# A change to a kernel

A Trainium2 kernel in Tile. Each change is traced through the code before it is run; then its result is given, and at the end why.

## The kernel

This version passes the check below. Parts that the changes do not touch are left out, as marked.

~~~python
from contextlib import ExitStack
import concourse.bass as bass
import concourse.tile as tile
from concourse import mybir
from concourse._compat import with_exitstack
F32 = mybir.dt.float32
AF = mybir.ActivationFunctionType
ALU = mybir.AluOpType
AX = mybir.AxisListType
PSUM = bass.MemoryType.PSUM
P = 128
KT = 2
TB = 512
NCH = TB // P
TA = 256
NCA = TA // P
EPS = 1e-5
C_ID, C_CAUS, C_MEAN, C_NH, C_HM, C_HM2, C_WIN, C_END = 0, 128, 256, 384, 512, 520, 536, 792
V_C = 0
V_A = 4
VA = {"bq": 0, "bk": 2, "bo": 4, "g1": 6, "b1": 8, "g2": 10, "b2": 12, "bf1": 14, "bf2": 22}
VA_N = 24
V_F = V_A + 3 * VA_N
VF = {"lg": 0, "lb": 2, "b1a": 4, "b1g": 10, "b2": 16}
VF_N = 18
V_END = V_F + 2 * VF_N
HID_CH = [114] * 5 + [112]
@with_exitstack
def block_kernel(ctx: ExitStack, tc: tile.TileContext, t: dict, out: bass.AP):
    nc = tc.nc
    x_in = t["x"]
    B, S, D = x_in.shape
    NB = S // TB
    LA = t["Wq"].shape[0]
    DFF = t["W1"].shape[2]
    NF = DFF // P
    LF = t["wqkv"].shape[0]
    INNER = t["wo"].shape[1]
    HID = t["w2"].shape[1]
    NH = 8
    HD = 17
    const = ctx.enter_context(tc.tile_pool(name="const", bufs=1))
    xres = ctx.enter_context(tc.tile_pool(name="xres", bufs=B * NB))
    cst = const.tile([P, C_END], F32, name="cst")
    nc.sync.dma_start(cst, t["consts"])
    vec = const.tile([P, V_END], F32, name="vec")
    nc.sync.dma_start(vec, t["vecs"])
    ident = cst[:, C_ID : C_ID + P]
    caus = cst[:, C_CAUS : C_CAUS + P]
    mean_w = cst[:, C_MEAN : C_MEAN + P]
    nhalf = cst[:, C_NH : C_NH + P]
    hmask = cst[:, C_HM : C_HM + 8]
    hm2 = cst[:, C_HM2 : C_HM2 + 16]
    win = cst[:, C_WIN : C_WIN + 256]
    eps_t = const.tile([P, 1], F32, name="eps_t")
    nc.gpsimd.memset(eps_t, EPS)
    mhalf = const.tile([P, 16], F32, name="mhalf")
    nc.gpsimd.memset(mhalf, -0.5)
    mod = const.tile([P, 6, KT, B], F32, name="mod")
    omt = const.tile([P, LA, 8, 2, 8], F32, name="omt")
    bvb = const.tile([P, LA, D], F32, name="bvb")
    nc.gpsimd.dma_start(bvb, t["bv"].partition_broadcast(P))
    nc.scalar.preload_act_table_set("natural_log_exp_and_others")
    def in_turns(ahead, a, b):
        for _ in range(ahead):
            next(a, None)
        live = [a, b]
        while live:
            live = [g for g in live if next(g, live) is not live]
    def pipelined(chains, lag):
        chains, live = iter(chains), []
        while True:
# ... lines 73 to 78 left out
            for e in list(live):
                e[1] += 1
                if next(e[0], live) is live:
                    live.remove(e)
    def layer_norm(src, dst, gain, bias, psum_tile, work, rpool):
        n = src.shape[2]
        def mean_of(v, name):
            m = psum_tile(name)[:, :n]
            for kt in range(KT):
                nc.tensor.matmul(m, mean_w, v[:, kt, :], start=(kt == 0), stop=(kt == KT - 1))
            return m
        mean = mean_of(src, "mean")
        d = work.tile([P, KT, n], F32, tag="w4", name="ln_d")
        nc.vector.tensor_tensor(d, src, mean.unsqueeze(1).to_broadcast([P, KT, n]), ALU.subtract)
        sq = work.tile([P, KT, n], F32, tag="w4", name="ln_sq")
        nc.scalar.activation(sq, d, AF.Square)
        yield
        var = mean_of(sq, "var")
        rs = rpool.tile([P, n], F32, tag="rs", name="ln_rs")
        nc.scalar.activation(rs, var, AF.Ln, bias=eps_t)
        nc.scalar.activation(rs, rs, AF.Exp, scale=-0.5)
        nc.vector.tensor_tensor(d, d, rs.unsqueeze(1).to_broadcast([P, KT, n]), ALU.mult)
        for kt in range(KT):
            nc.vector.tensor_scalar(dst[kt], d[:, kt, :], gain(kt), bias(kt), ALU.mult, ALU.add)
    xT = {}
    with ExitStack() as c1:
        wp = c1.enter_context(tc.tile_pool(name="wA", bufs=1))
        psum = c1.enter_context(tc.tile_pool(name="psA", bufs=1, space=PSUM))
        def mm_tile(name):
            return psum.tile([P, TB], F32, tag="mm", name=name, bufs=2)
        def sm_tile(name):
            return psum.tile([P, 16 * HD], F32, tag="sm", name=name, bufs=2)
        with tc.tile_pool(name="pro", bufs=1) as pro:
            wmod = pro.tile([P, KT, 6 * D], F32, name="wmod")
            nc.scalar.dma_start(wmod, t["wmod"].rearrange("(k p) n -> p k n", p=P))
            om_rep = pro.tile([P, LA, 8], F32, name="om_rep")
            for h in range(8):
                nc.gpsimd.dma_start(om_rep[16 * h : 16 * h + 16], t["omega"].rearrange("l d m -> d l m"))
            W = {}
            for l in range(LA):
                for n, (name, kts, width) in enumerate(
                    (("Wq", KT, D), ("Wk", KT, D), ("Wv", KT, D), ("Wo", KT, D), ("W1", KT, DFF), ("W2", NF, D))
                ):
                    w = wp.tile([P, kts, width], F32, name=f"{name}{l}")
                    (nc.sync if n % 2 else nc.scalar).dma_start(
                        w, t[name][l].rearrange("(k p) n -> p k n", p=P)
                    )
                    W[name, l] = w
            cv = vec[:, V_C : V_C + KT * B]
            sg = pro.tile([P, KT * B], F32, name="sg")
            nc.scalar.activation(sg, cv, AF.Exp, scale=-1.0)
            nc.vector.tensor_scalar(sg, sg, 1.0, None, ALU.add)
            nc.vector.reciprocal(sg, sg)
            nc.vector.tensor_tensor(sg, sg, cv, ALU.mult)
            pm = mm_tile("pm")
            for m in range(6 * KT):
# ... lines 135 to 145 left out
            for i in (2, 5):
                sgn = pro.tile([P, KT, B], F32, name=f"sgn{i}")
                nc.vector.tensor_scalar(sgn, mod[:, i], 0.0, 2.0, ALU.is_ge, ALU.mult)
                nc.vector.tensor_scalar(sgn, sgn, -1.0, None, ALU.add)
                neg = pro.tile([P, KT, B], F32, name=f"neg{i}")
                nc.vector.tensor_scalar(neg, mod[:, i], -1.0, None, ALU.mult)
                nc.vector.tensor_tensor(neg, neg, mod[:, i], ALU.max)
                nc.vector.tensor_scalar(neg, neg, 0.25, None, ALU.max)
                nc.vector.tensor_tensor(mod[:, i], sgn, neg, ALU.mult)
            for l in range(LA):
                nc.vector.tensor_tensor(
                    omt[:, l].rearrange("p h s m -> p (h s) m"),
                    om_rep[:, l, :].unsqueeze(1).to_broadcast([P, 16, 8]),
                    hm2.unsqueeze(2).to_broadcast([P, 16, 8]),
                    ALU.mult,
                )
        hp = c1.enter_context(tc.tile_pool(name="hA", bufs=4))
        work = c1.enter_context(tc.tile_pool(name="workA", bufs=5))
        rp = c1.enter_context(tc.tile_pool(name="rA", bufs=2))
        fp = c1.enter_context(tc.tile_pool(name="featA", bufs=2))
        sp = c1.enter_context(tc.tile_pool(name="smallA", bufs=2))
        def load_block(b, n):
            xin = work.tile([P, NCA, D], F32, tag="w4", name="xin")
            nc.sync.dma_start(
                xin, x_in[b, n * TA : (n + 1) * TA, :].rearrange("(c p) d -> p c d", p=P)
            )
            at = n * TA % TB
            if at == 0:
                xT[b, n * TA // TB] = xres.tile([P, KT, TB], F32, tag="x", name=f"x_{b}_{n}")
            xt = xT[b, n * TA // TB][:, :, at : at + TA]
            tp = mm_tile("xtp").rearrange("p (k c) -> p k c", k=KT)
            for kt in range(KT):
                for c in range(NCA):
                    nc.tensor.transpose(
                        tp[:, kt, c * P : (c + 1) * P], xin[:, c, kt * P : (kt + 1) * P], ident
                    )
            nc.scalar.copy(xt, tp)
            return xt
        state = {}
        def favor_layer(b, n, l, h):
            va = V_A + l * VA_N
            def v(name, i=0):
                return vec[:, va + VA[name] + i : va + VA[name] + i + 1]
            om = omt[:, l].rearrange("p h s m -> p (h s m)")
            xs, xq = {}, {}
            for wn, bn in (("Wq", "bq"), ("Wk", "bk")):
                pq = mm_tile("pq").rearrange("p (g c) -> p g c", g=KT)
                for g in range(KT):
                    for kt in range(KT):
                        nc.tensor.matmul(
                            pq[:, g, :],
                            W[wn, l][:, kt, g * P : (g + 1) * P],
# ... lines 198 to 201 left out
                xs[wn] = fp.tile([P, KT, TA], F32, tag=f"xs{wn}", name="xs")
                for g in range(KT):
                    nc.vector.tensor_scalar(xs[wn][:, g, :], pq[:, g, :], v(bn, g), 0.5, ALU.add, ALU.mult)
                xq[wn] = fp.tile([P, KT, TA], F32, tag=f"xq{wn}", name="xq")
                nc.scalar.activation(xq[wn], xs[wn], AF.Square)
            yield
            feat = []
            for wn in ("Wq", "Wk"):
                pu = mm_tile("pu").rearrange("p (g c) -> p g c", g=KT)
                for g in range(KT):
                    nc.tensor.matmul(pu[:, g, :], om, xs[wn][:, g, :], start=True, stop=False)
                    nc.tensor.matmul(pu[:, g, :], nhalf, xq[wn][:, g, :], start=False, stop=True)
                ft = fp.tile([P, KT, TA], F32, tag=f"f{wn}", name="ft")
                nc.scalar.activation(ft, pu, AF.Exp)
                feat.append(ft)
            qf, kf = feat
            pk = mm_tile("pk").rearrange("p (c g f) -> p c g f", c=NCA, g=KT)
            for c in range(NCA):
                for g in range(KT):
                    cs = slice(c * P, (c + 1) * P)
                    nc.tensor.matmul(pk[:, c, g, :], xs["Wk"][:, g, cs], om, start=True, stop=False)
                    nc.tensor.matmul(pk[:, c, g, :], xq["Wk"][:, g, cs], nhalf, start=False, stop=True)
            ktm = fp.tile([P, NCA, KT, P], F32, tag="ktm", name="ktm")
            nc.scalar.activation(ktm, pk, AF.Exp)
            yield
            aT = fp.tile([P, KT, TA], F32, tag="aT", name="aT", bufs=1)
            for c in range(NCA):
                cs = slice(c * P, (c + 1) * P)
                pv = sm_tile("pv")
                for kt in range(KT):
                    nc.tensor.matmul(
                        pv[:, :D], h[:, kt, cs], W["Wv", l][:, kt, :], start=(kt == 0), stop=(kt == KT - 1)
                    )
                va_t = sp.tile([P, 16, HD], F32, tag="vaug", name="vaug", bufs=3)
                nc.gpsimd.memset(va_t[:, :, 16:17], 1.0)
                nc.vector.tensor_tensor(
                    va_t[:, :, :16],
                    pv[:, :D].rearrange("p (h d) -> p h d", h=16),
                    bvb[:, l, :].rearrange("p (h d) -> p h d", h=16),
                    ALU.add,
                )
                vflat = va_t.rearrange("p h d -> p (h d)")
                att = []
                for g in range(KT):
                    qe = sp.tile([P, 8, P], F32, tag="qe", name="qe")
                    nc.gpsimd.tensor_tensor(
                        qe,
                        qf[:, g, cs].unsqueeze(1).to_broadcast([P, 8, P]),
                        hmask.unsqueeze(2).to_broadcast([P, 8, P]),
                        ALU.mult,
                    )
                    for hh in range(2):
                        sc = psum.tile([P, 4, P], F32, tag="sc", name="sc", bufs=2)
                        nc.tensor.matmul(
                            sc, kf[:, g, cs], qe[:, 4 * hh : 4 * hh + 4, :], start=True, stop=True
                        )
                        am = sp.tile([P, 4, P], F32, tag="att", name="att", bufs=5)
                        nc.vector.tensor_tensor(
                            am, sc, caus.unsqueeze(1).to_broadcast([P, 4, P]), ALU.mult
                        )
                        att.append(am)
                    yield
                st = state.get((b, l))
                nd = sm_tile("nd").rearrange("p (h d) -> p h d", h=16)
                for g in range(KT):
                    if st is not None:
                        nc.tensor.matmul(
                            nd[:, 8 * g : 8 * g + 8, :].rearrange("p h d -> p (h d)"),
                            qf[:, g, cs],
                            st[:, g * 8 * HD : (g + 1) * 8 * HD],
                            start=True,
                            stop=False,
                        )
                    for j in range(8):
                        hd = 8 * g + j
                        nc.tensor.matmul(
                            nd[:, hd, :],
                            att[hd // 4][:, hd % 4, :],
                            va_t[:, hd, :],
                            start=st is None,
                            stop=(st is None or j == 7),
                        )
                if (n + 1) * TA < S or c < NCA - 1:
                    su = sm_tile("su")
                    for g in range(KT):
                        gs = slice(g * 8 * HD, (g + 1) * 8 * HD)
                        nc.tensor.matmul(su[:, gs], ktm[:, c, g, :], vflat[:, gs], start=True, stop=True)
                    new = sp.tile([P, 16 * HD], F32, tag=f"st{b}{l}", name="st")
                    nc.vector.tensor_tensor(
                        new.rearrange("p (g h d) -> p g h d", g=KT, h=8),
                        su.rearrange("p (g h d) -> p g h d", g=KT, h=8),
                        hmask.unsqueeze(1).unsqueeze(3).to_broadcast([P, KT, 8, HD]),
                        ALU.mult,
                    )
                    if st is not None:
                        nc.vector.tensor_tensor(new, new, st, ALU.add)
                    state[b, l] = new
                rd = sp.tile([P, 16], F32, tag="rd", name="rd")
                nc.vector.tensor_scalar(rd.unsqueeze(2), nd[:, :, 16:17], 16e-6, None, ALU.add)
                nc.vector.reciprocal(rd, rd)
                a = sp.tile([P, D], F32, tag="a", name="a")
                nc.vector.tensor_tensor(
                    a.rearrange("p (h d) -> p h d", h=16),
                    nd[:, :, :16],
                    rd.unsqueeze(2).to_broadcast([P, 16, 16]),
                    ALU.mult,
                )
                yield
                pt = sm_tile("pt")
                for kt in range(KT):
                    nc.tensor.transpose(pt[:, kt * P : (kt + 1) * P], a[:, kt * P : (kt + 1) * P], ident)
                nc.scalar.copy(aT[:, :, cs], pt[:, : KT * P].rearrange("p (k c) -> p k c", k=KT))
            yield
            s = work.tile([P, KT, TA], F32, tag="w4", name="s1")
            po = mm_tile("po").rearrange("p (m c) -> p m c", m=KT)
            for m in range(KT):
                for kt in range(KT):
                    nc.tensor.matmul(
                        po[:, m, :],
                        W["Wo", l][:, kt, m * P : (m + 1) * P],
                        aT[:, kt, :],
                        start=(kt == 0),
                        stop=(kt == KT - 1),
                    )
            for m in range(KT):
                nc.vector.scalar_tensor_tensor(
                    s[:, m, :], po[:, m, :], v("bo", m), h[:, m, :], ALU.add, ALU.add
                )
            yield
            h1 = hp.tile([P, KT, TA], F32, tag="h1", name="h1", bufs=3)
            yield from layer_norm(
                s, [h1[:, 0, :], h1[:, 1, :]], lambda k: v("g1", k), lambda k: v("b1", k), mm_tile, work, rp
            )
            yield
            acc = [psum.tile([P, TA], F32, tag="acc", name=f"acc{m}", bufs=2) for m in range(KT)]
            fr = {}
            for f in range(NF + 1):
                if f < NF:
                    pf = psum.tile([P, TA], F32, tag="sc", name="pf", bufs=2)
                    for kt in range(KT):
                        nc.tensor.matmul(
                            pf,
                            W["W1", l][:, kt, f * P : (f + 1) * P],
                            h1[:, kt, :],
                            start=(kt == 0),
                            stop=(kt == KT - 1),
                        )
                    fr[f] = fp.tile([P, TA], F32, tag="fr", name="fr", bufs=3)
                    nc.scalar.activation(fr[f], pf, AF.Relu, bias=v("bf1", f))
                if f > 0:
                    for m in range(KT):
                        nc.tensor.matmul(
                            acc[m],
                            W["W2", l][:, f - 1, m * P : (m + 1) * P],
                            fr[f - 1],
                            start=(f == 1),
                            stop=(f == NF),
                        )
                if f % 2:
                    yield
            s = work.tile([P, KT, TA], F32, tag="w4", name="s2")
            for m in range(KT):
                nc.vector.scalar_tensor_tensor(
                    s[:, m, :], acc[m], v("bf2", m), h1[:, m, :], ALU.add, ALU.add
                )
            yield
            h2 = hp.tile([P, KT, TA], F32, tag="h", name="h2")
            yield from layer_norm(
                s, [h2[:, 0, :], h2[:, 1, :]], lambda k: v("g2", k), lambda k: v("b2", k), mm_tile, work, rp
            )
            return h2
        def favor_stack(b):
            for n in range(S // TA):
                xt = load_block(b, n)
                yield
                h = hp.tile([P, KT, TA], F32, tag="h", name="h0")
                yield from layer_norm(
                    xt,
                    [h[:, 0, :], h[:, 1, :]],
                    lambda k: mod[:, 1, k, b : b + 1],
                    lambda k: mod[:, 0, k, b : b + 1],
                    mm_tile,
                    work,
                    rp,
                )
                yield
                for l in range(LA):
                    h = yield from favor_layer(b, n, l, h)
                    yield
                for kt in range(KT):
                    nc.vector.scalar_tensor_tensor(
                        xt[:, kt, :], h[:, kt, :], mod[:, 2, kt, b : b + 1], xt[:, kt, :], ALU.mult, ALU.add
                    )
        in_turns(9, favor_stack(0), favor_stack(1))
    with ExitStack() as c2:
        strm = c2.enter_context(tc.tile_pool(name="strm", bufs=B * NB + 1))
        hnp = c2.enter_context(tc.tile_pool(name="hn", bufs=2))
        wp = c2.enter_context(tc.tile_pool(name="wF", bufs=1))
        work = c2.enter_context(tc.tile_pool(name="workF", bufs=8))
        rp = c2.enter_context(tc.tile_pool(name="rF", bufs=2))
        ap_ = c2.enter_context(tc.tile_pool(name="attF", bufs=2))
        psum = c2.enter_context(tc.tile_pool(name="psF", bufs=1, space=PSUM))
        def mm2(name):
            return psum.tile([P, TB], F32, tag="mm", name=name, bufs=3)
        def new_stream(b, n, before):
            s = strm.tile([P, 2 * TB + 1], F32, tag="s", name=f"s_{b}_{n}")
            if before is None:
                nc.gpsimd.memset(s[:, TB : TB + 1], 0.0)
            else:
                nc.gpsimd.tensor_copy(s[:, TB : TB + 1], before[:, 2 * TB : 2 * TB + 1])
            return s
        def rows(s):
            return [s[:, :TB], s[:, TB + 1 :]]
        cur = {}
        def enter(b, n):
            s = new_stream(b, n, cur.get((b, n - 1)))
            cur[b, n] = s
            yield from layer_norm(
                xT[b, n],
                rows(s),
                lambda k: mod[:, 4, k, b : b + 1],
                lambda k: mod[:, 3, k, b : b + 1],
                mm2,
                work,
                rp,
            )
        pipelined([enter(b, n) for n in range(NB) for b in range(B)], 1)
        for l in range(LF):
            vf = V_F + l * VF_N
            def v(name, i=0, rows_=P, vf=vf):
                return vec[:rows_, vf + VF[name] + i : vf + VF[name] + i + 1]
            wqkv = wp.tile([P, KT, 3 * INNER], F32, tag="wqkv", name="wqkv")
            nc.sync.dma_start(wqkv, t["wqkv"][l].rearrange("(k p) n -> p k n", p=P))
            wo = wp.tile([P, INNER // P, D], F32, tag="wo", name="wo")
            nc.scalar.dma_start(wo, t["wo"][l].rearrange("(k p) n -> p k n", p=P))
            rc = wp.tile([P, S // P, 2, 64], F32, tag="rc", name="rc")
            nc.sync.dma_start(rc, t["rope_c"])
            rsn = wp.tile([P, S // P, 2, 64], F32, tag="rsn", name="rsn")
            nc.scalar.dma_start(rsn, t["rope_s"])
            qks = wp.tile([P, 2, 64], F32, tag="qks", name="qks")
            nc.gpsimd.dma_start(qks[:, 0, :], t["q_scale"][l].partition_broadcast(P))
            nc.gpsimd.dma_start(qks[:, 1, :], t["k_scale"][l].partition_broadcast(P))
            w1 = wp.tile([P, KT, 2 * HID], F32, tag="w1", name="w1")
            nc.sync.dma_start(w1, t["w1"][l].rearrange("(k p) n -> p k n", p=P))
            w2 = wp.tile([HID_CH[0], len(HID_CH), D], F32, tag="w2", name="w2")
# ... lines 447 to 463 left out
            def attn_tile(b, n, c):
                s = cur[b, n]
                ti = n * NCH + c
                qk = work.tile([P, 2, NH, 64], F32, tag="w4", name="qk")
                vt = ap_.tile([P, INNER], F32, tag="v", name="vt", bufs=3)
# ... lines 469 to 482 left out
                sq = work.tile([P, 2 * NH, 64], F32, tag="w4", name="sq")
                nc.scalar.activation(sq, qk.rearrange("p i h d -> p (i h) d"), AF.Square)
                ss = ap_.tile([P, 2 * NH], F32, tag="ss", name="ss")
# ... lines 486 to 488 left out
                rot = work.tile([P, 2, NH, 64], F32, tag="w4", name="rot")
# ... lines 490 to 504 left out
                qT = ap_.tile([P, NH // 2, P], F32, tag="qT", name="qT")
                kT = ap_.tile([P, NH // 2, P], F32, tag="kT", name="kT", bufs=3)
                for i, dst in ((0, qT), (1, kT)):
                    tp = psum.tile([P, TB], F32, tag="tr", name="tp", bufs=2)
# ... lines 509 to 524 left out
                mx = ap_.tile([P, NH], F32, tag="mx", name="mx")
                sm = ap_.tile([P, NH], F32, tag="sum", name="sum")
                av = psum.tile([P, NH, 64], F32, tag="av", name="av", bufs=1)
                probs = []
                for hg in range(2):
                    pm = work.tile([P, 4, nj * P], F32, tag="w4", name="pm")
                    probs.append(pm)
                    sp_ = psum.tile([P, 2, TB], F32, tag="sim", name="sim", bufs=1)
# ... lines 533 to 569 left out
                for hg in range(2):
                    pm = probs[hg]
                    for h2 in range(2):
                        hd0 = 4 * hg + 2 * h2
                        tp = psum.tile([P, TB], F32, tag="tr", name="ptp", bufs=2)
# ... lines 575 to 580 left out
                        pT = ap_.tile([P, TB], F32, tag="pT", name="pT", bufs=3)
# ... lines 582 to 599 left out
                ot = ap_.tile([P, INNER], F32, tag="ot", name="ot")
# ... lines 601 to 607 left out
                tp = psum.tile([P, TB], F32, tag="tr", name="otp", bufs=2)
                for k in range(INNER // P):
                    nc.tensor.transpose(tp[:, k * P : (k + 1) * P], ot[:, k * P : (k + 1) * P], ident)
                oT = ap_.tile([P, TB], F32, tag="oT", name="oT")
# ... lines 612 to 631 left out
            def mlp_block(b, n):
                y = mid[b, n]
                hb = hnp.tile([P, KT, TB], F32, tag="hn", name="hn")
# ... lines 635 to 644 left out
                acc = psum.tile([P, KT, TB], F32, tag="sim", name="acc", bufs=1)
                ge = {}
                for f in range(len(HID_CH) + 1):
                    if f < len(HID_CH):
                        w, o = HID_CH[f], f * HID_CH[0]
                        pg = psum.tile([P, TB], F32, tag="tr", name="pg", bufs=2)
# ... lines 651 to 660 left out
                        ge[f] = ap_.tile([HID_CH[0], TB], F32, tag="pT", name="ge", bufs=3)
# ... lines 662 to 665 left out
                    if f > 0:
                        w = HID_CH[f - 1]
                        for m in range(KT):
                            nc.tensor.matmul(
                                acc[:, m, :],
                                w2[:w, f - 1, m * P : (m + 1) * P],
                                ge[f - 1][:w, :],
                                start=(f == 1),
                                stop=(f == len(HID_CH)),
                            )
                    yield
                last = l == LF - 1
                if not last:
                    z = new_stream(b, n, nxt.get((b, n - 1)))
                    zr = rows(z)
                else:
                    z = work.tile([P, KT, TB], F32, tag="w4", name="z")
                    zr = [z[:, 0, :], z[:, 1, :]]
                for m in range(KT):
                    nc.vector.scalar_tensor_tensor(
                        zr[m], acc[:, m, :], v("b2", m), rows(y)[m], ALU.add, ALU.add
                    )
                nxt[b, n] = z
                if last:
                    for m in range(KT):
                        nc.vector.scalar_tensor_tensor(
                            zr[m], zr[m], mod[:, 5, m, b : b + 1], xT[b, n][:, m, :], ALU.mult, ALU.add
                        )
                    res = work.tile([P, NCH, D], F32, tag="w4", name="res")
                    for c2_ in range(NCH // 2):
                        tp = psum.tile([P, 2, D], F32, tag="tr", name="ztp", bufs=2)
                        for u in range(2):
                            c = 2 * c2_ + u
                            for m in range(KT):
                                nc.tensor.transpose(
                                    tp[:, u, m * P : (m + 1) * P], zr[m][:, c * P : (c + 1) * P], ident
                                )
                        nc.scalar.copy(res[:, 2 * c2_ : 2 * c2_ + 2, :], tp)
                    nc.sync.dma_start(
                        out[b, n * TB : (n + 1) * TB, :].rearrange("(c p) d -> p c d", p=P), res
                    )
            pipelined([mlp_block(b, n) for b in range(B) for n in range(NB)], 6)
            cur = nxt
_PLAIN = {
    "x": "L0_attn_x",
    "Wq": "L0_attn_Wq",
    "Wk": "L0_attn_Wk",
    "Wv": "L0_attn_Wv",
    "Wo": "L0_attn_Wo",
    "W1": "L0_attn_W1",
# ... lines 716 to 725 left out
}
def _consts():
    import numpy as np
    c = np.zeros((P, C_END), np.float32)
# ... lines 730 to 739 left out
    return c
def _rope(S, dh=64, window=128):
    import numpy as np
    f = np.float32
# ... lines 744 to 757 left out
    return out
def _vecs(inp):
    import numpy as np
    v = np.zeros((P, V_END), np.float32)
    def put(col, a, width=P):
        for k in range(0, len(a), width):
            part = a[k : k + width]
            v[: len(part), col + k // width] = part
    c = inp["L0_c"]
    for kt in range(KT):
# ... lines 768 to 786 left out
def kernel(**inputs):
# ... lines 788 to 796 left out
    args = {
        k: nc.dram_tensor(f"in_{k}_dram", a.shape, mybir.dt.from_np(a.dtype), kind="ExternalInput").ap()
# ... lines 799 to 801 left out
    out = nc.dram_tensor("out_0_dram", shape, F32, kind="ExternalOutput").ap()
# ... lines 803 to 807 left out
~~~

## The check

Each version is built for the chip and then run in the instruction-level simulator with its race detector on. The run must end, and the outputs must be finite and agree with the reference within bounds. A version can fail by a data race, a semaphore race, a deadlock, NaN or inf, wrong values, a read of memory that it has not written, or a refusal by the build. The simulator fills memory that was never written with NaN and refuses most reads of bytes that still belong to an earlier tile. Tile gives a tile its slot at its first write; tiles of one tag take their slots in the order in which the code first writes them, while other ready work may be reordered; a deadlock over slots is found when the kernel is built.

## Change 1, to the kernel above

~~~diff
--- before.py
+++ after.py
@@ -38,7 +38,6 @@
     INNER = t["wo"].shape[1]
     HID = t["w2"].shape[1]
     NH = 8
-    HD = 17
     const = ctx.enter_context(tc.tile_pool(name="const", bufs=1))
     xres = ctx.enter_context(tc.tile_pool(name="xres", bufs=B * NB))
     cst = const.tile([P, C_END], F32, name="cst")
@@ -106,8 +105,6 @@
         psum = c1.enter_context(tc.tile_pool(name="psA", bufs=1, space=PSUM))
         def mm_tile(name):
             return psum.tile([P, TB], F32, tag="mm", name=name, bufs=2)
-        def sm_tile(name):
-            return psum.tile([P, 16 * HD], F32, tag="sm", name=name, bufs=2)
         with tc.tile_pool(name="pro", bufs=1) as pro:
             wmod = pro.tile([P, KT, 6 * D], F32, name="wmod")
             nc.scalar.dma_start(wmod, t["wmod"].rearrange("(k p) n -> p k n", p=P))
@@ -182,6 +179,17 @@
             nc.scalar.copy(xt, tp)
             return xt
         state = {}
+        zsum = {}
+        zeros = rp.tile([P, TA], F32, tag="zeros", name="zeros", bufs=1)
+        nc.gpsimd.memset(zeros, 0.0)
+        par = rp.tile([P, 2], F32, tag="par", name="par", bufs=1)
+        nc.vector.tensor_reduce(par, hmask.rearrange("p (i q) -> p q i", q=2), AX.X, ALU.add)
+        vpads = [
+            rp.tile([P, NCA, 8, 4, 16], F32, tag=f"vp{i}", name=f"vp{i}", bufs=1) for i in range(3)
+        ]
+        for vp in vpads:
+            nc.gpsimd.memset(vp, 0.0)
+        turn = [0]
         def favor_layer(b, n, l, h):
             va = V_A + l * VA_N
             def v(name, i=0):
@@ -215,102 +223,146 @@
                 nc.scalar.activation(ft, pu, AF.Exp)
                 feat.append(ft)
             qf, kf = feat
-            pk = mm_tile("pk").rearrange("p (c g f) -> p c g f", c=NCA, g=KT)
+            qe = sp.tile([P, KT, 2, TA], F32, tag="qe", name="qe")
+            for q in range(2):
+                nc.vector.tensor_scalar(qe[:, :, q, :], qf, par[:, q : q + 1], None, ALU.mult)
+            pv = mm_tile("pv").rearrange("p (c d) -> p c d", c=NCA)
+            for c in range(NCA):
+                for kt in range(KT):
+                    nc.tensor.matmul(
+                        pv[:, c, :],
+                        h[:, kt, c * P : (c + 1) * P],
+                        W["Wv", l][:, kt, :],
+                        start=(kt == 0),
+                        stop=(kt == KT - 1),
+                    )
+            vp = vpads[turn[0] % len(vpads)]
+            turn[0] += 1
+            for c in range(NCA):
+                nc.vector.tensor_tensor(
+                    vp[:, c, :, 0::3, :],
+                    pv[:, c, :].rearrange("p (i q d) -> p i q d", q=2, d=16),
+                    bvb[:, l, :].rearrange("p (i q d) -> p i q d", q=2, d=16),
+                    ALU.add,
+                )
+            yield
+            z = fp.tile([P, KT, TA], F32, tag=f"z{b}{l}", name="z")
+            zb = zsum.get((b, l))
+            for g in range(KT):
+                nc.vector.tensor_tensor_scan(
+                    z[:, g, :],
+                    kf[:, g, :],
+                    zeros,
+                    0.0 if zb is None else zb[:, g, TA - 1 : TA],
+                    ALU.add,
+                    ALU.add,
+                )
+            zsum[b, l] = z
+            qz = fp.tile([P, KT, TA], F32, tag="qz", name="qz")
+            nc.gpsimd.tensor_tensor(qz, qf, z, ALU.mult)
+            tk = mm_tile("tk").rearrange("p (c g f) -> p c g f", c=NCA, g=KT)
             for c in range(NCA):
                 for g in range(KT):
-                    cs = slice(c * P, (c + 1) * P)
-                    nc.tensor.matmul(pk[:, c, g, :], xs["Wk"][:, g, cs], om, start=True, stop=False)
-                    nc.tensor.matmul(pk[:, c, g, :], xq["Wk"][:, g, cs], nhalf, start=False, stop=True)
+                    nc.tensor.transpose(tk[:, c, g, :], kf[:, g, c * P : (c + 1) * P], ident)
             ktm = fp.tile([P, NCA, KT, P], F32, tag="ktm", name="ktm")
-            nc.scalar.activation(ktm, pk, AF.Exp)
+            nc.scalar.copy(ktm, tk)
+            def scores(c):
+                cs = slice(c * P, (c + 1) * P)
+                scs = [psum.tile([P, KT, 2, P], F32, tag="sc", name="sc", bufs=4) for _ in range(4)]
+                for g in range(KT):
+                    for i in range(4):
+                        rs_ = slice(32 * i, 32 * i + 32)
+                        nc.tensor.matmul(
+                            scs[i][:, g], kf[rs_, g, cs], qe[rs_, g, :, cs], start=True, stop=True
+                        )
+                out_ = []
+                for i in range(4):
+                    am = sp.tile([P, 2 * KT, P], F32, tag="att", name="att", bufs=8)
+                    nc.vector.tensor_tensor(
+                        am,
+                        scs[i].rearrange("p g q c -> p (g q) c"),
+                        caus.unsqueeze(1).to_broadcast([P, 2 * KT, P]),
+                        ALU.mult,
+                    )
+                    out_.append(am)
+                return out_
+            att = [scores(0)]
             yield
-            aT = fp.tile([P, KT, TA], F32, tag="aT", name="aT", bufs=1)
+            su = mm_tile("su").rearrange("p (c g f) -> p c g f", c=NCA, g=KT)
+            for c in range(NCA):
+                for g in range(KT):
+                    nc.tensor.matmul(
+                        su[:, c, g, :],
+                        ktm[:, c, g, :],
+                        vp[:, c, 4 * g : 4 * g + 4, 0::3, :],
+                        start=True,
+                        stop=True,
+                    )
+            sm = sp.tile([P, NCA, KT, P], F32, tag="sum", name="sum")
+            nc.vector.tensor_tensor(
+                sm.rearrange("p c g (h d) -> p (c g) h d", h=8),
+                su.rearrange("p c g (h d) -> p (c g) h d", h=8),
+                hmask.unsqueeze(1).unsqueeze(3).to_broadcast([P, NCA * KT, 8, 16]),
+                ALU.mult,
+            )
+            states = [state.get((b, l))]
+            for c in range(NCA):
+                if states[c] is None:
+                    states.append(sm[:, c])
+                else:
+                    new = sp.tile([P, KT, P], F32, tag=f"st{b}{l}", name="st", bufs=3)
+                    nc.gpsimd.tensor_tensor(new, states[c], sm[:, c], ALU.add)
+                    states.append(new)
+            state[b, l] = states[NCA]
+            att.append(scores(1))
+            den = mm_tile("den")[:, : NCA * 16].rearrange("p (c h) -> p c h", c=NCA)
+            for c in range(NCA):
+                for g in range(KT):
+                    nc.tensor.matmul(
+                        den[:, c, 8 * g : 8 * g + 8],
+                        qz[:, g, c * P : (c + 1) * P],
+                        hmask,
+                        start=True,
+                        stop=True,
+                    )
+            rd = sp.tile([P, NCA, 16], F32, tag="rd", name="rd")
+            nc.vector.tensor_scalar(rd, den, 16e-6, None, ALU.add)
+            nc.vector.reciprocal(rd, rd)
+            rr = sp.tile([P, NCA * KT, P], F32, tag="rr", name="rr")
+            nc.vector.tensor_copy(
+                rr.rearrange("p a (h d) -> p (a h) d", d=16),
+                rd.rearrange("p c h -> p (c h)").unsqueeze(2).to_broadcast([P, NCA * 16, 16]),
+            )
+            yield
+            nd = psum.tile([P, KT, TA], F32, tag="nd", name="nd", bufs=1)
             for c in range(NCA):
                 cs = slice(c * P, (c + 1) * P)
-                pv = sm_tile("pv")
-                for kt in range(KT):
-                    nc.tensor.matmul(
-                        pv[:, :D], h[:, kt, cs], W["Wv", l][:, kt, :], start=(kt == 0), stop=(kt == KT - 1)
-                    )
-                va_t = sp.tile([P, 16, HD], F32, tag="vaug", name="vaug", bufs=3)
-                nc.gpsimd.memset(va_t[:, :, 16:17], 1.0)
-                nc.vector.tensor_tensor(
-                    va_t[:, :, :16],
-                    pv[:, :D].rearrange("p (h d) -> p h d", h=16),
-                    bvb[:, l, :].rearrange("p (h d) -> p h d", h=16),
-                    ALU.add,
-                )
-                vflat = va_t.rearrange("p h d -> p (h d)")
-                att = []
-                for g in range(KT):
-                    qe = sp.tile([P, 8, P], F32, tag="qe", name="qe")
-                    nc.gpsimd.tensor_tensor(
-                        qe,
-                        qf[:, g, cs].unsqueeze(1).to_broadcast([P, 8, P]),
-                        hmask.unsqueeze(2).to_broadcast([P, 8, P]),
-                        ALU.mult,
-                    )
-                    for hh in range(2):
-                        sc = psum.tile([P, 4, P], F32, tag="sc", name="sc", bufs=2)
-                        nc.tensor.matmul(
-                            sc, kf[:, g, cs], qe[:, 4 * hh : 4 * hh + 4, :], start=True, stop=True
-                        )
-                        am = sp.tile([P, 4, P], F32, tag="att", name="att", bufs=5)
-                        nc.vector.tensor_tensor(
-                            am, sc, caus.unsqueeze(1).to_broadcast([P, 4, P]), ALU.mult
-                        )
-                        att.append(am)
-                    yield
-                st = state.get((b, l))
-                nd = sm_tile("nd").rearrange("p (h d) -> p h d", h=16)
+                st = states[c]
                 for g in range(KT):
                     if st is not None:
                         nc.tensor.matmul(
-                            nd[:, 8 * g : 8 * g + 8, :].rearrange("p h d -> p (h d)"),
-                            qf[:, g, cs],
-                            st[:, g * 8 * HD : (g + 1) * 8 * HD],
-                            start=True,
-                            stop=False,
-                        )
-                    for j in range(8):
-                        hd = 8 * g + j
-                        nc.tensor.matmul(
-                            nd[:, hd, :],
-                            att[hd // 4][:, hd % 4, :],
-                            va_t[:, hd, :],
-                            start=st is None,
-                            stop=(st is None or j == 7),
-                        )
-                if (n + 1) * TA < S or c < NCA - 1:
-                    su = sm_tile("su")
-                    for g in range(KT):
-                        gs = slice(g * 8 * HD, (g + 1) * 8 * HD)
-                        nc.tensor.matmul(su[:, gs], ktm[:, c, g, :], vflat[:, gs], start=True, stop=True)
-                    new = sp.tile([P, 16 * HD], F32, tag=f"st{b}{l}", name="st")
-                    nc.vector.tensor_tensor(
-                        new.rearrange("p (g h d) -> p g h d", g=KT, h=8),
-                        su.rearrange("p (g h d) -> p g h d", g=KT, h=8),
-                        hmask.unsqueeze(1).unsqueeze(3).to_broadcast([P, KT, 8, HD]),
-                        ALU.mult,
-                    )
-                    if st is not None:
-                        nc.vector.tensor_tensor(new, new, st, ALU.add)
-                    state[b, l] = new
-                rd = sp.tile([P, 16], F32, tag="rd", name="rd")
-                nc.vector.tensor_scalar(rd.unsqueeze(2), nd[:, :, 16:17], 16e-6, None, ALU.add)
-                nc.vector.reciprocal(rd, rd)
-                a = sp.tile([P, D], F32, tag="a", name="a")
-                nc.vector.tensor_tensor(
-                    a.rearrange("p (h d) -> p h d", h=16),
-                    nd[:, :, :16],
-                    rd.unsqueeze(2).to_broadcast([P, 16, 16]),
-                    ALU.mult,
-                )
-                yield
-                pt = sm_tile("pt")
-                for kt in range(KT):
-                    nc.tensor.transpose(pt[:, kt * P : (kt + 1) * P], a[:, kt * P : (kt + 1) * P], ident)
-                nc.scalar.copy(aT[:, :, cs], pt[:, : KT * P].rearrange("p (k c) -> p k c", k=KT))
+                            nd[:, g, cs], st[:, g, :], qf[:, g, cs], start=True, stop=False,
+                            skip_group_check=True,
+                        )
+                    for q in range(2):
+                        for i in range(4):
+                            nc.tensor.matmul(
+                                nd[32 * i : 32 * i + 32, g, cs],
+                                vp[:, c, 4 * g + i, 2 * q : 2 * q + 2, :],
+                                att[c][i][:, 2 * g + q, :],
+                                start=(st is None and q == 0),
+                                stop=(q == 1),
+                                skip_group_check=True,
+                                tile_position=(0, 32 * i),
+                            )
+            rt = mm_tile("rt").rearrange("p (g c) -> p g c", g=KT)
+            for c in range(NCA):
+                for g in range(KT):
+                    nc.tensor.transpose(rt[:, g, c * P : (c + 1) * P], rr[:, c * KT + g, :], ident)
+            rb = fp.tile([P, KT, TA], F32, tag="rb", name="rb")
+            nc.scalar.copy(rb, rt)
+            aT = fp.tile([P, KT, TA], F32, tag="aT", name="aT", bufs=1)
+            nc.vector.tensor_tensor(aT, nd, rb, ALU.mult)
             yield
             s = work.tile([P, KT, TA], F32, tag="w4", name="s1")
             po = mm_tile("po").rearrange("p (m c) -> p m c", m=KT)
@@ -333,11 +385,11 @@
                 s, [h1[:, 0, :], h1[:, 1, :]], lambda k: v("g1", k), lambda k: v("b1", k), mm_tile, work, rp
             )
             yield
-            acc = [psum.tile([P, TA], F32, tag="acc", name=f"acc{m}", bufs=2) for m in range(KT)]
+            acc = psum.tile([P, KT, TA], F32, tag="acc", name="acc", bufs=1)
             fr = {}
             for f in range(NF + 1):
                 if f < NF:
-                    pf = psum.tile([P, TA], F32, tag="sc", name="pf", bufs=2)
+                    pf = psum.tile([P, TA], F32, tag="sc", name="pf", bufs=4)
                     for kt in range(KT):
                         nc.tensor.matmul(
                             pf,
@@ -351,18 +403,19 @@
                 if f > 0:
                     for m in range(KT):
                         nc.tensor.matmul(
-                            acc[m],
+                            acc[:, m, :],
                             W["W2", l][:, f - 1, m * P : (m + 1) * P],
                             fr[f - 1],
-                            start=(f == 1),
+                            start=(f == 1 and m == 0),
                             stop=(f == NF),
+                            skip_group_check=True,
                         )
                 if f % 2:
                     yield
             s = work.tile([P, KT, TA], F32, tag="w4", name="s2")
             for m in range(KT):
                 nc.vector.scalar_tensor_tensor(
-                    s[:, m, :], acc[m], v("bf2", m), h1[:, m, :], ALU.add, ALU.add
+                    s[:, m, :], acc[:, m, :], v("bf2", m), h1[:, m, :], ALU.add, ALU.add
                 )
             yield
             h2 = hp.tile([P, KT, TA], F32, tag="h", name="h2")
~~~

### Trace

1. Hunks in order.
 - `HD = 17` goes, and `sm_tile` with tag "sm" (2 PSUM slots).
 - New in pool rA: `zeros` [P,256], `par` [P,2], and three `vp{i}` tiles [P,2,8,4,16]. `zsum` and `turn` are Python state.
 - `favor_layer`: `qe` becomes [P,2,2,256]. `pv`, `tk`, `su`, `den` and `rt` use the mm tag. New featA tags are `z{b}{l}`, `qz` and `rb`. smallA gets `att` with 8 slots, `sum`, `st{b}{l}` with 3 slots, `rd` and `rr`; `vaug` and `a` go. PSUM tag "sc" grows to 4 slots, and "nd" is new with 1.
 - FFN: `acc` becomes one bank with bufs=1, `pf` uses 4 "sc" slots, and `start` is set only at `f == 1 and m == 0`.

2. PSUM banks. mm takes 2 slots of 512 fp32, or 2 banks. sc is [P,2,2,128] = 512 fp32, so its 4 slots take 4 banks. nd is [P,2,256], 1 bank; acc is [P,2,256], 1 bank. The sum is 8 of 8, so it fits exactly.

3. Names. No printed line still uses `HD` or `sm_tile`. Lines 135 to 145 are left out and are not guessed at. `rp` and `hmask` are defined before `zeros` and `par` are made. `zeros` and `vpads` are memset in full, and `par` is reduced from `hmask`, so each is written before its first read.

4. Does `vp` keep its zeros where the matmul expects them? `vp[:, c, :, 0::3, :]` writes positions 0 and 3 of the four. For q=0 the stationary slice `2 * q : 2 * q + 2` is positions 0,1 = (v, 0). For q=1 it is positions 2,3 = (0, v). Positions 1 and 2 are never rewritten. The stationary operand is 32 columns wide, landing on `nd[32 * i : 32 * i + 32]`, which suits `tile_position=(0, 32 * i)`. The moving operand of `su` takes 4·2·16 = 128 columns. The layout holds.

5. Do `scores` matmuls from different row tiles share a bank? `rs_` selects row group i, and its output is `scs[i]`, a tile of its own. The PSUM page of the Trainium skill says that writes of different row tiles into one bank collide; here each row tile has its own bank, so this hazard does not arise.

6. Accumulation flags in `nd`. First trip n=0, c=0: st is None, and q=0 uses start=True on each quadrant i, clearing that bank × quadrant. q=1 has start=False and adds. Then g=1 starts again and clears bits for the same quadrants, but the g=0 columns are already complete, and only bits, not data, are cleared. For c=1, st is `sm[:,0]`; the full 128-partition matmul starts, and then both q accumulate. The sums survive.

7. `acc`. At f=1, m=0 starts and clears the bank's bits; m=1 finds its columns clear and overwrites. From f=2 to f=8 both halves accumulate. This is the skill's first idiom for two groups in one bank, with disjoint columns.

8. State. At n=0, `states` = [None, sm0, sm0+sm1], so one `st` tile is made. At n=1, two more are made, and the reads are of the carried one and the first new one; three live tiles meet three slots. n=2 needs the slot of the first, free after n=1's `nd` matmuls, which do not depend on n=2. The scan carries `zb[:, g, TA - 1 : TA]` from the preceding `z`, two slots deep. This is consistent.

9. Could `att` slots lock up between the two chains? Eight slots, eight tiles per layer per chain. Suppose chain a holds 4 from `scores(0)`, chain b holds 4, and a's `scores(1)` wants more. The c=0 `nd` matmuls read only `att[0]`, `vp`, `states[0]` and `qf`, all made without a's `scores(1)`, so they can be reordered ahead and release those slots. Exactly how the yields align cannot be settled cheaply; nothing shown closes a cycle, but the single `nd` slot makes the risk nonzero.

10. Operands. GpSimd's new `qz` and `st` adds touch SBUF only. VectorE's `aT` takes `nd` from PSUM and `rb` from SBUF, and the score masks take one PSUM input each, so the one-PSUM-input limit is kept. `tensor_tensor_scan` reads `kf` and `zeros` in SBUF, both starting at partition 0.

11. SBUF space. Sizes: `mod` and `V_A = 4` with KT=2 give B=2; `"bf1": 14` to 22 gives NF=8, DFF=1024; `V_F = V_A + 3 * VA_N` gives LA=3; D=256. Bytes per partition while the first phase is open:
 - const: 3168 + 448 + 96 + 1536 + 3072 + 68 = 8388.
 - wA: per layer 4·2048 + 8192 + 8192 = 24576, times 3 = 73728.
 - hA: 4·2048 + 3·2048 = 14336. workA: 5·2048 = 10240.
 - rA: rs 2048, zeros 1024, par 8, vp 3·4096 = 12288; total 15368.
 - featA: xs and xq 4·4096 = 16384, f 8192, ktm 4096, aT 2048, fr 3072, z 6 tags·2·2048 = 24576, qz 4096, rb 4096; total 66560.
 - smallA: qe 8192, att 16384, sum 4096, st 6 tags·3·1024 = 18432, rd 256, rr 4096; total 51456.

12. The running sum is 8388 + 73728 + 14336 + 10240 + 15368 + 66560 + 51456 = 240076 bytes, without xres. xres adds B·NB·4096, at least 8192. The SBUF page of the Trainium skill gives 224 KiB = 229376 bytes active per partition and about 208 KiB = 212992 usable. Pool "pro" has closed by then and is not counted.

13. Is the method sound on the passing version? There rA is 2048, featA is 33792, and smallA is 8192 + 10240 + 3264 + 13056 + 128 + 2048 = 36928. The sum is 179460 plus xres; even eight xres tiles give 212228, under 212992. So the method admits the old code, and growth is 240076 − 179460 = 60616 bytes. It comes mainly from z (24576), the vp tiles (12288), qz and rb (8192), and att (6144).

14. Could the layer count be lower? `LA` comes from a tensor shape, and `_vecs` is left out, but the vector table reserves three layers of VA. All pools in question are open together inside `c1`, and each tag reserves its bufs, so no reuse between z, st and the weights is visible.

15. Weighing: dataflow, bank use, flags and operands trace as correct. A slot deadlock is only possible. The space excess is met when slots are laid out, before any simulation: more than 10 KiB over the active SBUF even before xres. The forecast is that the build will refuse the kernel for lack of SBUF space.

Verdict before the run: the build refuses it (chance of passing: 10 in 100).

### Result

The version was refused by the build.

~~~text
ValueError: Not enough space for pool "featA" with 65 kb per partition, max_allocated=0 in MemoryType.SB. There was 56.59375 kb per partition left
  Pool allocated at kernel.py:162
  line 857, in kernel: block_kernel(tc, args, out)
~~~

## Trying a fix

Steps 11 to 13 found this fault. Their featA total of 66560 bytes is the message's 65 kb. Against it stand 56.59375 kb, that is 57952 bytes, and smallA's 51456 bytes must still follow. A repair has to free 60064 bytes across rA, featA and smallA.

~~~diff
--- before.py
+++ after.py
@@ -186,9 +186,8 @@
         nc.vector.tensor_reduce(par, hmask.rearrange("p (i q) -> p q i", q=2), AX.X, ALU.add)
         vpads = [
-            rp.tile([P, NCA, 8, 4, 16], F32, tag=f"vp{i}", name=f"vp{i}", bufs=1) for i in range(3)
+            rp.tile([P, NCA, 8, 3, 16], F32, tag=f"vp{i}", name=f"vp{i}", bufs=1) for i in range(B)
         ]
         for vp in vpads:
             nc.gpsimd.memset(vp, 0.0)
-        turn = [0]
         def favor_layer(b, n, l, h):
             va = V_A + l * VA_N
@@ -224,7 +223,4 @@
                 feat.append(ft)
             qf, kf = feat
-            qe = sp.tile([P, KT, 2, TA], F32, tag="qe", name="qe")
-            for q in range(2):
-                nc.vector.tensor_scalar(qe[:, :, q, :], qf, par[:, q : q + 1], None, ALU.mult)
             pv = mm_tile("pv").rearrange("p (c d) -> p c d", c=NCA)
             for c in range(NCA):
@@ -237,9 +233,8 @@
                         stop=(kt == KT - 1),
                     )
-            vp = vpads[turn[0] % len(vpads)]
-            turn[0] += 1
+            vp = vpads[b]
             for c in range(NCA):
                 nc.vector.tensor_tensor(
-                    vp[:, c, :, 0::3, :],
+                    vp[:, c, :, 0::2, :],
                     pv[:, c, :].rearrange("p (i q d) -> p i q d", q=2, d=16),
                     bvb[:, l, :].rearrange("p (i q d) -> p i q d", q=2, d=16),
@@ -247,5 +242,5 @@
                 )
             yield
-            z = fp.tile([P, KT, TA], F32, tag=f"z{b}{l}", name="z")
+            z = fp.tile([P, KT, TA], F32, tag="z", name="z")
             zb = zsum.get((b, l))
             for g in range(KT):
@@ -254,11 +249,12 @@
                     kf[:, g, :],
                     zeros,
-                    0.0 if zb is None else zb[:, g, TA - 1 : TA],
+                    0.0 if zb is None else zb[:, g, :],
                     ALU.add,
                     ALU.add,
                 )
-            zsum[b, l] = z
-            qz = fp.tile([P, KT, TA], F32, tag="qz", name="qz")
-            nc.gpsimd.tensor_tensor(qz, qf, z, ALU.mult)
+            zc = fp.tile([P, KT, 1], F32, tag=f"zc{b}{l}", name="zc", bufs=1)
+            nc.vector.tensor_copy(zc, z[:, :, TA - 1 : TA])
+            zsum[b, l] = zc
+            nc.gpsimd.tensor_tensor(z, qf, z, ALU.mult)
             tk = mm_tile("tk").rearrange("p (c g f) -> p c g f", c=NCA, g=KT)
             for c in range(NCA):
@@ -269,4 +265,9 @@
             def scores(c):
                 cs = slice(c * P, (c + 1) * P)
+                qe = sp.tile([P, KT, 2, P], F32, tag="qe", name="qe")
+                for q in range(2):
+                    nc.vector.tensor_scalar(
+                        qe[:, :, q, :], qf[:, :, cs], par[:, q : q + 1], None, ALU.mult
+                    )
                 scs = [psum.tile([P, KT, 2, P], F32, tag="sc", name="sc", bufs=4) for _ in range(4)]
                 for g in range(KT):
@@ -274,9 +275,9 @@
                         rs_ = slice(32 * i, 32 * i + 32)
                         nc.tensor.matmul(
-                            scs[i][:, g], kf[rs_, g, cs], qe[rs_, g, :, cs], start=True, stop=True
+                            scs[i][:, g], kf[rs_, g, cs], qe[rs_, g, :, :], start=True, stop=True
                         )
                 out_ = []
                 for i in range(4):
-                    am = sp.tile([P, 2 * KT, P], F32, tag="att", name="att", bufs=8)
+                    am = sp.tile([P, 2 * KT, P], F32, tag="att", name="att", bufs=4)
                     nc.vector.tensor_tensor(
                         am,
@@ -287,5 +288,4 @@
                     out_.append(am)
                 return out_
-            att = [scores(0)]
             yield
             su = mm_tile("su").rearrange("p (c g f) -> p c g f", c=NCA, g=KT)
@@ -295,5 +295,5 @@
                         su[:, c, g, :],
                         ktm[:, c, g, :],
-                        vp[:, c, 4 * g : 4 * g + 4, 0::3, :],
+                        vp[:, c, 4 * g : 4 * g + 4, 0::2, :],
                         start=True,
                         stop=True,
@@ -306,14 +306,7 @@
                 ALU.mult,
             )
-            states = [state.get((b, l))]
-            for c in range(NCA):
-                if states[c] is None:
-                    states.append(sm[:, c])
-                else:
-                    new = sp.tile([P, KT, P], F32, tag=f"st{b}{l}", name="st", bufs=3)
-                    nc.gpsimd.tensor_tensor(new, states[c], sm[:, c], ALU.add)
-                    states.append(new)
-            state[b, l] = states[NCA]
-            att.append(scores(1))
+            states = [state.get((b, l)), sm[:, 0]]
+            if states[0] is not None:
+                nc.gpsimd.tensor_tensor(sm[:, 0], sm[:, 0], states[0], ALU.add)
             den = mm_tile("den")[:, : NCA * 16].rearrange("p (c h) -> p c h", c=NCA)
             for c in range(NCA):
@@ -321,5 +314,5 @@
                     nc.tensor.matmul(
                         den[:, c, 8 * g : 8 * g + 8],
-                        qz[:, g, c * P : (c + 1) * P],
+                        z[:, g, c * P : (c + 1) * P],
                         hmask,
                         start=True,
@@ -329,9 +322,4 @@
             nc.vector.tensor_scalar(rd, den, 16e-6, None, ALU.add)
             nc.vector.reciprocal(rd, rd)
-            rr = sp.tile([P, NCA * KT, P], F32, tag="rr", name="rr")
-            nc.vector.tensor_copy(
-                rr.rearrange("p a (h d) -> p (a h) d", d=16),
-                rd.rearrange("p c h -> p (c h)").unsqueeze(2).to_broadcast([P, NCA * 16, 16]),
-            )
             yield
             nd = psum.tile([P, KT, TA], F32, tag="nd", name="nd", bufs=1)
@@ -339,4 +327,5 @@
                 cs = slice(c * P, (c + 1) * P)
                 st = states[c]
+                att = scores(c)
                 for g in range(KT):
                     if st is not None:
@@ -349,6 +338,6 @@
                             nc.tensor.matmul(
                                 nd[32 * i : 32 * i + 32, g, cs],
-                                vp[:, c, 4 * g + i, 2 * q : 2 * q + 2, :],
-                                att[c][i][:, 2 * g + q, :],
+                                vp[:, c, 4 * g + i, q : q + 2, :],
+                                att[i][:, 2 * g + q, :],
                                 start=(st is None and q == 0),
                                 stop=(q == 1),
@@ -356,12 +345,19 @@
                                 tile_position=(0, 32 * i),
                             )
+            new = sp.tile([P, KT, P], F32, tag=f"st{b}{l}", name="st", bufs=1)
+            nc.gpsimd.tensor_tensor(new, states[1], sm[:, 1], ALU.add)
+            state[b, l] = new
             rt = mm_tile("rt").rearrange("p (g c) -> p g c", g=KT)
             for c in range(NCA):
+                rr = sp.tile([P, KT, P], F32, tag="rr", name="rr")
+                nc.vector.tensor_copy(
+                    rr.rearrange("p g (h d) -> p (g h) d", d=16),
+                    rd[:, c, :].unsqueeze(2).to_broadcast([P, 16, 16]),
+                )
                 for g in range(KT):
-                    nc.tensor.transpose(rt[:, g, c * P : (c + 1) * P], rr[:, c * KT + g, :], ident)
-            rb = fp.tile([P, KT, TA], F32, tag="rb", name="rb")
-            nc.scalar.copy(rb, rt)
+                    nc.tensor.transpose(rt[:, g, c * P : (c + 1) * P], rr[:, g, :], ident)
             aT = fp.tile([P, KT, TA], F32, tag="aT", name="aT", bufs=1)
-            nc.vector.tensor_tensor(aT, nd, rb, ALU.mult)
+            nc.scalar.copy(aT, rt)
+            nc.vector.tensor_tensor(aT, nd, aT, ALU.mult)
             yield
             s = work.tile([P, KT, TA], F32, tag="w4", name="s1")
~~~

Smaller vp pads free 6144 bytes, which leaves 64096 for the last two pools. featA falls to 38080 and smallA to 24832, together 62912. Four att slots suffice because scores(c) and its nd matmuls now stand in one step. The single st slot is rewritten only after its last reader. The margin is about 1 KiB, and faults in the 32-row matmuls, the scan or the accumulation, hidden so far, may still show. Chance of passing: 70 in 100.

The patched version passed the check.

The pass confirms that the trimmed pools fit and that the values stay right; it proves no single hunk, and the patched version was not run on a chip. The patch cures the fault for the check. It gives up computing both chunks' scores ahead of `nd`, half the `att` slots, and the separate `qz` and `rb` tiles. The first try says a repair must free bytes "across rA, featA and smallA"; bytes freed in any pool open beside them would count too.

## Why change 1 failed

Pools open together must fit one SBUF partition, and each tag reserves its size times its `bufs`, live or not. The SBUF page of the Trainium skill gives the limit; the build enforces it. Before the change, no prefix-sum tiles, no padded values and smaller state and `att` tags kept the sum just inside, and little room was left for any growth.

On a chip. The build refuses this version, so no program exists and nothing reaches a chip.

The trace in hindsight. Steps 11 and 12 decided it, and their sums recount. Step 13's eight `xres` tiles were a supposition, since the shapes are not printed; the reported remainder agrees with eight to within 212 bytes, though neither tile count nor limit is shown independently. Step 12's "at least 8192" was true but loose. The refusal came at featA, before smallA was placed. The slot doubt in step 9 stays open for the failing version, which was never scheduled. The patched version builds with four `att` slots, but it moves `scores(c)` next to its `nd` matmuls, so it does not settle that doubt.

To carry over. When a change adds or enlarges tiles or raises `bufs`, multiply each tag's bytes per partition by its bufs, count a tag with loop indices, such as `z{b}{l}`, once per index value, and add every pool open at the same time, resident ones like `xres` included, before tracing dataflow.
